# A change to a kernel

A Trainium2 kernel in raw Bass. Each change is traced through the code before it is run; then its result is given, and at the end why.

## The inputs

From the reference program:

~~~python
kernel_name = 'mk_prb_d1_jaxref_r8_336b27'
_drawn_inputs = setup_inputs
def setup_inputs(seed: int=0):
    np.random.seed(seed)
    _w = jnp.asarray
    def _L0_attn_setup():
        import jax, jax.numpy as jnp
        import numpy as np
        EPS = 1e-06
        def _rmsnorm(x, scale):
            var = jnp.mean(jnp.square(x), axis=-1, keepdims=True)
            return x * jax.lax.rsqrt(var + EPS) * scale
        key = jax.random.key(seed)
        ks = jax.random.split(key, 6)
        B, S, D, H, Dh = (2, 256, 128, 16, 64)
        x = jax.random.normal(ks[0], (B, S, D), dtype=jnp.float32)
        norm_scale = jnp.ones((D,), dtype=jnp.float32)
        wq = jax.random.normal(ks[1], (D, H, Dh), dtype=jnp.float32) / np.sqrt(D)
        wk = jax.random.normal(ks[2], (D, H, Dh), dtype=jnp.float32) / np.sqrt(D)
        wv = jax.random.normal(ks[3], (D, H, Dh), dtype=jnp.float32) / np.sqrt(D)
        w_out = jax.random.normal(ks[4], (H, Dh, D), dtype=jnp.float32) / np.sqrt(H * Dh)
        b_out = jnp.zeros((D,), dtype=jnp.float32)
        return {'x': x, 'norm_scale': norm_scale, 'wq': wq, 'wk': wk, 'wv': wv, 'w_out': w_out, 'b_out': b_out}
    _L0_attn_in = _L0_attn_setup()
    def _L0_ffn_setup():
        import jax, jax.numpy as jnp
        import numpy as np
        EMB, HID, E, TOPK = (128, 512, 8, 2)
        key = jax.random.key(seed)
        ks = jax.random.split(key, 10)
        s = 0.02
        return {'x': jax.random.normal(ks[0], (4, 256, EMB), jnp.float32), 'rw1': s * jax.random.normal(ks[1], (EMB, HID), jnp.float32), 'rb1': jnp.zeros((HID,), jnp.float32), 'rw2': s * jax.random.normal(ks[2], (HID, E), jnp.float32), 'rb2': jnp.zeros((E,), jnp.float32), 'w1': s * jax.random.normal(ks[3], (E, EMB, HID), jnp.float32), 'b1': jnp.zeros((E, HID), jnp.float32), 'w2': s * jax.random.normal(ks[4], (E, HID, EMB), jnp.float32), 'b2': jnp.zeros((E, EMB), jnp.float32)}
    _L0_ffn_in = _L0_ffn_setup()
    _d = {'L0_attn_x': _L0_attn_in['x'], 'L0_attn_norm_scale': _L0_attn_in['norm_scale'], 'L0_attn_wq': _L0_attn_in['wq'], 'L0_attn_wk': _L0_attn_in['wk'], 'L0_attn_wv': _L0_attn_in['wv'], 'L0_attn_w_out': _L0_attn_in['w_out'], 'L0_attn_b_out': _L0_attn_in['b_out'], 'L0_ffn_rw1': _L0_ffn_in['rw1'], 'L0_ffn_rb1': _L0_ffn_in['rb1'], 'L0_ffn_rw2': _L0_ffn_in['rw2'], 'L0_ffn_rb2': _L0_ffn_in['rb2'], 'L0_ffn_w1': _L0_ffn_in['w1'], 'L0_ffn_b1': _L0_ffn_in['b1'], 'L0_ffn_w2': _L0_ffn_in['w2'], 'L0_ffn_b2': _L0_ffn_in['b2']}
    _x0 = _d['L0_attn_x']
    _d['L0_attn_x'] = jax.random.normal(jax.random.fold_in(jax.random.key(seed), 1), (16, 512, 128), dtype=_x0.dtype)
    del _x0
    return _d
def setup_inputs(seed=0):
    import zlib
    import numpy as np
    out = dict(_drawn_inputs(seed))
    spreads = {'L0_attn_norm_scale': (1.0, 0.2),
     'L0_attn_b_out': (0.0, 0.1),
     'L0_ffn_rb1': (0.0, 0.277),
     'L0_ffn_rb2': (0.0, 0.1),
     'L0_ffn_b1': (0.0, 0.46),
     'L0_ffn_b2': (0.0, 0.1)}
    factors = {}
    for name, (base, spread) in spreads.items():
        noise = np.random.default_rng([zlib.crc32(name.encode()), seed]).standard_normal(out[name].shape)
        drawn = base * np.exp(spread * noise) if base else spread * noise
        out[name] = jnp.asarray(drawn.astype(out[name].dtype))
    for name, factor in factors.items():
        out[name] = (out[name] * factor).astype(out[name].dtype)
    return out
~~~

## The kernel

This version passes the check below. Parts that the changes do not touch are left out, as marked.

~~~python
import itertools
from contextlib import ExitStack
import numpy as np
import concourse.bass as bass
from concourse import mybir
F32 = mybir.dt.float32
F32R = mybir.dt.float32r
I32 = mybir.dt.int32
U32 = mybir.dt.uint32
ALU = mybir.AluOpType
ACT = mybir.ActivationFunctionType
AX = mybir.AxisListType
P = 128
D = 128
S = 512
# ... lines 16 to 18 left out
QT = S // P
E = 8
HID = 512
NC = HID // P
GB = 2 * HP
GH = 4
STEPS = 8
RING = 12
PRB = 3
BIG = 1.0e30
ROW = 132
WARM = 16
WSPLIT = 24
LOADS = "id wk0 wk1 wq0 wq1 wv0 wv1 ns r10 rb1 r2 rb2 consts tri wo bo tiles bias".split()
SEMS = (["load_" + name for name in LOADS] + """
# ... lines 34 to 44 stand in the diff
class Engine:
    def __init__(self, eng):
        self.do = eng
        self.seen = {}
    def wait_ge(self, sem, value):
        if self.seen.get(sem.name, 0) < value:
            self.do.wait_ge(sem, value)
            self.seen[sem.name] = value
class Ring:
    def __init__(self):
        self.used = 0
        self.of = {}
    def take(self, use):
# ... lines 58 to 64 stand in the diff
    TIMES = 4 * UNITS
    REGION = T + S
    NT = (2 * T) // S + E - 1
    EARLY = NB // 2
    FIRST = EARLY * GB + 11
    LAST = NB - 1
    with ExitStack() as ctx:
        def sb(name, shape, dt=F32, to=ctx):
            return to.enter_context(nc.sbuf_tensor(name, shape, dt))
        xin = sb("xin", [P, 3, QT, D])
# ... lines 75 to 78 left out
        TILES = sb("TILES", [P, NT])
# ... lines 80 to 82 left out
        WO = sb("WO", [P, HP, D])
        RB2 = sb("RB2", [P, 1])
        RB1 = sb("RB1", [P, NC])
        RB1H = sb("RB1H", [P, NC])
# ... lines 87 to 90 left out
        mv = sb("mv", [P, NB, QT, 2])
        sqi = sb("sqi", [P, 2 * QT])
        sqo = sb("sqo", [P, NB, 2 * QT])
        HR = sb("HR", [P, QT, D])
        TOK = sb("TOK", [P, NB * QT], I32)
        HF = sb("HF", [P, S])
        V4 = sb("V4", [P, 2, S // 32, 2 * DH])
        QS = sb("QS", [P, 2, GH, S // 2])
        KS = sb("KS", [P, 2, GH, S])
        PR = sb("PR", [P, PRB, 2, S])
        PT = sb("PT", [P, 2, S // 32, 32 * RING])
        NM = sb("NM", [P, 4, 2])
        junk = sb("junk", [1, 4])
        RS = sb("RS", [P, 2, 2, STEPS])
        RI = sb("RI", [P, 2, 32])
        RT = sb("RT", [P, 2, 32])
        RB = sb("RB", [P, GH, S // 2])
        OT = sb("OT", [P, GH, S // 2])
        acc = sb("acc", [P, QT, D])
# ... lines 110 to 113 left out
        IDX = sb("IDX", [P, 3, 2, QT], U32)
        BIN = sb("BIN", [P, E, 16])
        BT = sb("BT", [P, 3, 16])
        IDW = sb("IDW", [P, 4, QT, 2])
        tot = sb("tot", [1, 4, E])
        toti = sb("toti", [1, 2, E], I32)
        tix = sb("tix", [1, 3, NT])
        tic = sb("tic", [1, NT, E])
        REG = sb("REG", [1, 2 * NT + E], I32)
        with ExitStack() as routing:
            XQ = sb("XQ", [P, 2, QT, D], F32, routing)
            XR = sb("XR", [P, 3, 2, QT, ROW], F32, routing)
            XT = sb("XT", [P, 2, S], F32R, routing)
            R1 = sb("R1", [P, 2, HID], F32R, routing)
            R2 = sb("R2", [P, NC, 32], F32, routing)
            HS = sb("HS", [P, NC, S], F32, routing)
            TH = sb("TH", [P, 2, S], F32, routing)
            LG4 = sb("LG4", [P, S], F32, routing)
            RAW = sb("RAW", [P, 2, 512], F32, routing)
            SPL = sb("SPL", [P, 2, 2, 512], F32R, routing)
            PAD = sb("PAD", [P, QT, ROW], F32, routing)
        E1 = sb("E1", [P, 2, 2, 512], F32R)
        E2 = sb("E2", [P, 2, 512])
        XG = sb("XG", [P, 2, QT, ROW])
        X2 = sb("X2", [P, 2, 2, S], F32R)
# ... lines 139 to 145 stand in the diff
        w_tab = nc.dram_tensor("w_tab", (E, P, 2 * 512), F32, kind="Internal").ap()
        b_tab = nc.dram_tensor("b_tab", (E, P, 16), F32, kind="Internal").ap()
        pairs = [ctx.enter_context(nc.psum_tensor(f"pair{i}", [P, 2, 512], F32)) for i in range(4)]
        bank = [pairs[i // 2][:, i % 2, :] for i in range(8)]
        ring = Ring()
        sem = {name: ctx.enter_context(nc.semaphore("s_" + name)) for name in SEMS}
# ... lines 152 to 154 left out
        full = [P, QT, D]
        iota8, iota72, regions = (CON[:, k, :] for k in range(3))
        def side(n, of, each=16):
            return sem[f"{n}_{of % 2}"], each * (of // 2 + 1)
# ... lines 159 to 162 left out
        def place_of(g, s):
            slot = (STEPS * g + s) % RING
            return slot, sorted((STEPS * g + k) % RING for k in range(STEPS)).index(slot)
        SLOTS = sorted([FIRST + 12 * k for k in range(NT - (UNITS - FIRST // 4 - 1))] + [4 * u + 2 for u in range(FIRST // 4 + 1, UNITS)])
        PLAN = {G: [] for G in range(TIMES + 8)}
        LATE = {G: [] for G in range(TIMES + 8)}
        PLAN[FIRST - 1].append((0, "turn"))
        for i, G in enumerate(SLOTS):
            if i + 1 < NT:
                PLAN[G].append((i + 1, "turn"))
            if i:
                PLAN[G].append((i - 1, "y"))
            PLAN[G] += [(i, "h", c) for c in range(NC)]
            LATE[G + 1] += [(i, c) for c in (2, 3)]
            if i:
                PLAN[G].append((i - 1, "back"))
        PLAN[TIMES - 1].append((NT - 1, "y"))
        PLAN[TIMES].append((NT - 1, "back"))
        ADDED = {}
        ADDS = []
        for G in range(TIMES + 8):
# ... lines 184 to 198 left out
        def _(eng):
            pe = Engine(eng)
            free = {}
            def came_free(bk):
                if bk in free:
                    pe.wait_ge(*free[bk])
            def turn(bk, rows):
                for t in range(QT):
                    m = pe.do.transpose(bank[bk][:, t * P:(t + 1) * P], rows(t), idn[:])
                return m
            def turn_h(b):
# ... lines 210 to 216 left out
                turn(bk, lambda t: HR[:, t, :]).then_inc(sem["pe_hT"])
                free[bk] = sem["dve_hf"], b + 1
            def turn_x(r):
# ... lines 220 to 223 left out
                turn(bk, lambda t: XR[:, r % 3, 0, t, 0:D]).then_inc(sem["pe_xT"])
                free[bk] = sem["dve_xTs"], r + 1
            def values(g, t):
                b, f = divmod(g, 2)
                bk = ring.take(("V", g, t))
                pe.wait_ge(sem["dve_hf"], b + 1)
# ... lines 230 to 238 left out
                free[bk] = sem["act_V"], 4 * g + t + 1
            def keys(g, c):
# ... lines 241 to 243 left out
                pe.wait_ge(sem["dve_hf"], b + 1)
                pe.wait_ge(sem[f"load_wk{f}"], 16)
                came_free(bk)
                pe.do.matmul(bank[bk], WK[:, pair], HF[:], start=True, stop=True).then_inc(sem["pe_k"])
                free[bk] = sem["act_k"], 4 * g + c + 1
            def queries(u, j):
                g, half = divmod(u, 2)
                b, f = divmod(g, 2)
                bk = ring.take(("q", u, j))
                pe.wait_ge(sem["dve_hf"], b + 1)
                pe.wait_ge(sem[f"load_wq{f}"], 16)
                came_free(bk)
                for i in range(2):
                    pair = slice((GH * f + 2 * j + i) * P, (GH * f + 2 * j + i) * P + P)
                    m = pe.do.matmul(bank[bk][:, 256 * i:256 * i + 256], WQ[:, pair], HF[:, 256 * half:256 * half + 256],
                                     start=True, stop=True)
                m.then_inc(sem["pe_q"])
                free[bk] = sem["act_q"], 2 * u + j + 1
            def scores(u, s):
# ... lines 263 to 265 left out
                pe.wait_ge(sem["act_k"], 4 * g + 4)
                pe.wait_ge(sem["act_q"], 2 * u + 2)
                pe.wait_ge(sem["act_exp"], 2 * step - 2)
# ... lines 269 to 274 left out
            def weighted(u, half):
                g = u // 2
                if half == 0:
                    pe.wait_ge(sem["dve_tr"], STEPS * u + STEPS)
                    pe.wait_ge(sem["act_V"], 4 * g + 4)
# ... lines 280 to 291 left out
                if half == 1:
                    m.then_inc(sem["pe_PV"])
                    for a in range(GH):
                        free[GH + a] = sem["dve_OT"], 2 * u + a // 2 + 1
            def project_out(u):
# ... lines 297 to 303 left out
                free[bk] = sem["dve_acc"], u + 1
            def finish(b):
# ... lines 306 to 308 left out
                turn(bk, lambda t: acc[:, t, :]).then_inc(sem["pe_oT"])
                free[bk] = sem["dve_sum"], b + 1
# ... lines 311 to 333 left out
            def router(r, c):
# ... lines 335 to 340 left out
                three(pe, bank[bk], w, m).then_inc(sem["pe_r1"])
                free[bk] = sem["act_hz"], NC * r + c + 1
            def logits(r):
                bk = ring.take(("lg", r))
                pe.wait_ge(sem["pool_hs"], NC * r + NC)
# ... lines 346 to 351 left out
                free[bk] = sem["act_lgs"], r + 1
            def turn_logits(r):
                bk = ring.take(("lgT", r))
                pe.wait_ge(sem["act_lgs"], r + 1)
                pe.wait_ge(sem["load_id"], 16)
                came_free(bk)
                turn(bk, lambda t: LG4[:, t * P:(t + 1) * P]).then_inc(sem["pe_lgT"])
                free[bk] = sem["dve_gate"], 15 * r + 1
            def place(r):
# ... lines 361 to 369 left out
                free[bk] = sem["dve_at"], r + 1
            def route(G):
# ... lines 372 to 379 left out
                if r + 1 < NB and h == 7:
                    turn_x(r + 1)
            def routing(G):
                r, h = divmod(G, 8)
                if 0 < r <= NB and h == 3:
                    place(r - 1)
                if r < NB and h == 7:
                    turn_logits(r)
            def totals():
                bk = ring.take(("cnt",))
                pe.wait_ge(sem["dve_pm"], 5 * LAST + QT)
                came_free(bk)
                pe.do.matmul(bank[bk][:, 0:E], ONES[:], PM[:, LAST % 2, QT], start=True, stop=True).then_inc(sem["pe_cnt"])
                free[bk] = sem["dve_tot"], 1
            def turn_rows(i):
                bk = ring.take(("xg", i))
                pe.wait_ge(*side("rows", i))
                came_free(bk)
                turn(bk, lambda t: XG[:, i % 2, t, 0:D]).then_inc(sem["pe_xg"])
                free[bk] = sem["dve_xl"], i + 1
            def expert_in(i, c):
                bk = ring.take(("h1", i, c))
                w = [E1[:, i % 2, k, c * P:(c + 1) * P] for k in range(2)]
                m = [X2[:, i % 2, k] for k in range(2)]
                pe.wait_ge(sem["dve_xl"], i + 1)
                pe.wait_ge(*side("e1", i))
                came_free(bk)
                three(pe, bank[bk], w, m).then_inc(sem["pe_h1"])
                free[bk] = sem["act_zz"], NC * i + c + 1
            def expert_out(i):
                bk = ring.take(("w2", i))
# ... lines 411 to 431 stand in the diff
                for i, what, *c in PLAN[G]:
                    if what == "turn":
                        turn_rows(i)
                    if what == "h":
# ... lines 436 to 443 stand in the diff
            turn_h(0)
            for c in range(GH):
                keys(0, c)
                if c % 2:
                    queries(0, c // 2)
            turn_x(0)
            for G in range(TIMES + 8):
                u, k = divmod(G, 4)
                if u < UNITS:
                    scores(u, 2 * k)
                    scores(u, 2 * k + 1)
                if k < 2 and 0 < u <= UNITS:
                    weighted(u - 1, k)
                routing(G)
# ... lines 458 to 461 left out
        BANK = ring.of
        @block.vector
        def _(eng):
# ... lines 465 to 470 left out
            def variances(r):
# ... lines 472 to 476 left out
                dve.do.tensor_scalar(sqi[:, 0:QT], mv[:, r, :, 1], 1.0, 1e-5, ALU.mult, ALU.add).then_inc(sem["dve_var"])
                dve.do.tensor_scalar(sqi[:, QT:2 * QT], mv[:, r, :, 1], 1.0 + 1e-6, 1e-11, ALU.mult,
                                     ALU.add).then_inc(sem["dve_var"])
            def first_rows():
# ... lines 481 to 483 left out
                for t in range(QT):
                    dve.do.tensor_scalar(HR[:, t], xin[:, 0, t], mv[:, 0, t, 0:1], sqo[:, 0, QT + t:QT + t + 1],
                                         ALU.subtract, ALU.mult).then_inc(sem["dve_hc"])
            def full_h(b):
# ... lines 488 to 492 left out
                dve.do.tensor_scalar(HF[:], bank[BANK["hT", b]], NS[:], None, ALU.mult).then_inc(sem["dve_hf"])
            def split_x(r):
                dve.wait_ge(sem["act_xTs"], r + 1)
                dve.wait_ge(sem["pe_r1"], NC * r)
                dve.do.tensor_tensor(XT[:, 1, :], bank[BANK["xT", r]], XT[:, 0, :], ALU.subtract).then_inc(sem["dve_xTs"])
            def maxima(g, s):
                step = STEPS * g + s
                dve.wait_ge(sem["pe_S"], step + 1)
                if step >= 4:
                    dve.wait_ge(sem["act_exp"], 2 * step - 6)
                dve.do.tensor_reduce(NM[:, step % 4], pairs[s % 2][:], AX.X, ALU.max, negate=True).then_inc(sem["dve_max"])
            def turn_probs(g, s):
                step = STEPS * g + s
                slot = place_of(g, s)[0]
                dve.wait_ge(sem["act_exp"], 2 * step + 2)
                if step >= RING:
                    dve.wait_ge(sem["pe_PV"], (step - RING) // STEPS + 1)
                dve.do.transpose(PT[:].rearrange("p c k q -> p (c k) q")[:, :, 32 * slot:32 * slot + 32],
                                 PR[:, step % PRB].rearrange("p r k -> p (r k)")).then_inc(sem["dve_tr"])
            def weighted(g):
# ... lines 513 to 516 left out
                for a in (0, 2):
                    dve.do.tensor_tensor(OT[:, a:a + 2, :], pairs[2 + a // 2][:, :, 0:256], RB[:, a:a + 2, :],
                                         ALU.mult).then_inc(sem["dve_OT"])
            def denominators(g):
                dve.wait_ge(sem["act_exp"], 16 * g + 16)
# ... lines 522 to 525 left out
                dve.do.reciprocal(RI[:, g % 2, 0:2 * STEPS], RS[:, g % 2].rearrange("p r s -> p (r s)")).then_inc(sem["dve_ri"])
# ... lines 527 to 530 left out
            def project_out(u):
# ... lines 532 to 535 left out
                if part < 2:
# ... lines 537 to 539 left out
                    dve.do.tensor_scalar(dst, ps, BO[:], None, ALU.add).then_inc(sem["dve_acc"])
                else:
                    dve.wait_ge(sem["dve_acc"], u - 1)
                    dve.do.tensor_tensor(dst, ps, dst, ALU.add).then_inc(sem["dve_acc"])
            def finish(b):
# ... lines 545 to 558 left out
                dve.do.tensor_tensor(rows, ps, rows, ALU.add).then_inc(sem["dve_sum"])
# ... lines 560 to 565 left out
            def turn_logits(r):
# ... lines 567 to 570 left out
                dve.do.tensor_reduce(LG[:], parts, AX.X, ALU.add).then_inc(sem["dve_gate"])
# ... lines 572 to 579 left out
            def best(r):
# ... lines 581 to 583 left out
                if r:
                    dve.wait_ge(sem["pe_pos"], r)
                    dve.wait_ge(sem["act_tanh"], r)
# ... lines 587 to 591 left out
                dve.do.scalar_tensor_tensor(flat(code), flat(eq), -64.0, iota72, ALU.mult, ALU.add).then_inc(sem["dve_gate"])
# ... lines 593 to 597 left out
                dve.do.scalar_tensor_tensor(flat(rest), flat(one), -BIG, flat(LG[:]), ALU.mult, ALU.add).then_inc(sem["dve_gate"])
# ... lines 599 to 604 left out
            def second_place(r):
                at = 15 * r
                dve.wait_ge(sem["dve_gate"], at + 9)
                dve.do.scalar_tensor_tensor(flat(code), flat(eq), -64.0, iota72, ALU.mult, ALU.add).then_inc(sem["dve_gate"])
                dve.wait_ge(sem["dve_gate"], at + 10)
                dve.do.tensor_reduce(i1, code, AX.X, ALU.min).then_inc(sem["dve_gate"])
            def second_mask(r):
# ... lines 612 to 615 left out
                dve.do.tensor_tensor(mask, one, two, ALU.add).then_inc(sem["dve_gate"])
                dve.wait_ge(sem["dve_gate"], at + 13)
                dve.do.tensor_tensor(gap, m0, m1, ALU.subtract).then_inc(sem["dve_gate"])
            def counts(r):
                dve.wait_ge(sem["dve_gate"], 15 * r + 13)
                for t in range(QT):
                    if t or r:
                        dve.wait_ge(sem["dve_pm"], 5 * r + t)
                    else:
                        dve.wait_ge(sem["dve_pm0"], 1)
                    if r >= 2:
                        dve.wait_ge(sem["pe_pos"], r - 1)
                    dve.do.tensor_tensor(PM[:, r % 2, t + 1], PM[:, r % 2, t], mask[:, t], ALU.add).then_inc(sem["dve_pm"])
# ... lines 629 to 633 left out
            def positions(r):
                dve.wait_ge(sem["pe_pos"], r + 1)
                dve.wait_ge(sem["load_consts"], 16)
                dve.do.tensor_tensor(flat(gt[:, 6]), bank[BANK["pos", r]][:, 0:QT * E], regions, ALU.add).then_inc(sem["dve_at"])
            def place(r):
                at, picked = gt[:, 6], gt[:, 7]
                for k in range(2):
# ... lines 641 to 643 left out
                    dve.do.tensor_tensor(picked, gt[:, 2 + k], at, ALU.mult).then_inc(sem["dve_pk"])
# ... lines 645 to 647 left out
                    dve.do.tensor_reduce(gm[:, 6 + k], picked, AX.X, ALU.add).then_inc(sem["dve_row"])
# ... lines 649 to 652 left out
                    dve.wait_ge(sem["act_tanh"], r + 1)
                    dve.wait_ge(sem["pool_spare"], 1)
                    dve.do.tensor_scalar(XR[:, r % 3, k, :, D + 1], gm[:, 5], 0.5 - k, 0.5, ALU.mult,
                                         ALU.add).then_inc(sem["dve_wt"])
# ... lines 657 to 692 left out
            def totals():
# ... lines 694 to 696 left out
                ex, st, j = (tix[:, k] for k in range(3))
# ... lines 698 to 700 left out
                dve.do.tensor_copy(cnt, bank[BANK[("cnt",)]][lane, 0:E]).then_inc(sem["dve_tot"])
                dve.wait_ge(sem["dve_tot"], 1)
                dve.do.tensor_tensor(REG[:, 2 * NT:2 * NT + E], cnt, regions[lane, 0:E], ALU.add).then_inc(sem["dve_tot"])
                dve.wait_ge(sem["dve_tot"], 2)
                dve.do.tensor_scalar(toti[:, 0], cnt, float(S - 1), None, ALU.add).then_inc(sem["dve_tot"])
# ... lines 706 to 710 left out
                dve.do.tensor_tensor_scan(end, ONES[lane, 0:E], nt, 0.0, ALU.mult, ALU.add).then_inc(sem["dve_tot"])
                dve.wait_ge(sem["dve_tot"], 6)
                dve.do.tensor_tensor(cmp, i.unsqueeze(2).to_broadcast(wide_e), end.unsqueeze(1).to_broadcast(wide_e),
                                     ALU.is_gt).then_inc(sem["dve_tot"])
                dve.wait_ge(sem["dve_tot"], 7)
                dve.do.tensor_reduce(ex, cmp, AX.X, ALU.add).then_inc(sem["dve_tot"])
                dve.wait_ge(sem["dve_tot"], 8)
                dve.do.tensor_tensor(cmp, cmp, end.unsqueeze(1).to_broadcast(wide_e), ALU.mult).then_inc(sem["dve_tot"])
# ... lines 719 to 723 left out
                dve.do.tensor_scalar(j, j, float(S), -float(S), ALU.mult, ALU.add).then_inc(sem["dve_tot"])
                dve.wait_ge(sem["dve_tot"], 12)
                dve.do.scalar_tensor_tensor(REG[:, NT:2 * NT], ex, float(REGION), j, ALU.mult, ALU.add).then_inc(sem["dve_tot"])
                dve.wait_ge(sem["dve_tot"], 13)
                dve.do.tensor_scalar(REG[:, 0:NT], ex, float(E - 1), None, ALU.min).then_inc(sem["dve_tot"])
            def rows_low(i):
                dve.wait_ge(sem["act_xh"], i + 1)
                dve.wait_ge(sem["pe_h1"], NC * (i - 1))
                dve.do.tensor_tensor(X2[:, i % 2, 1], bank[BANK["xg", i]], X2[:, i % 2, 0], ALU.subtract).then_inc(sem["dve_xl"])
            def halves(i, c):
                n = i * NC + c
                dve.wait_ge(sem["act_zt"], n + 1)
                dve.wait_ge(sem["act_zz"], n + 1)
# ... lines 737 to 747 stand in the diff
                    totals()
# ... lines 749 to 760 stand in the diff
            dve.do.memset(PR[:, 2, 1, :], 1.0).then_inc(sem["dve_ones"])
            moments(0, range(QT))
            variances(0)
            first_rows()
            full_h(0)
            dve.wait_ge(sem["load_rb1"], 16)
            dve.do.tensor_scalar(RB1H[:], RB1[:], 0.5, None, ALU.mult).then_inc(sem["dve_rb1h"])
            dve.do.memset(PM[:, 0, 0], 0.0).then_inc(sem["dve_pm0"])
            split_x(0)
            for G in range(TIMES + 8):
                u, k = divmod(G, 4)
                if k == 0 and 0 < u <= UNITS:
                    denominators(u - 1)
# ... lines 774 to 781 stand in the diff
                attending(G)
                between(G)
                for i, c in LATE[G]:
                    halves(i, c)
                if u < UNITS:
                    turn_probs(u, 2 * k)
                    turn_probs(u, 2 * k + 1)
                route(G)
                if k == 2 and 0 < u <= UNITS:
# ... lines 791 to 793 left out
        def _(eng):
            act = Engine(eng)
            def weight_high(name, src, dst, c, scale):
                s = slice(c * 512, (c + 1) * 512)
                act.wait_ge(sem[f"load_{name}{c}"], 16)
                act.do.mul(dst[:, 0, s], src[:, s], scale).then_inc(sem["act_whi"])
            def keys(g, c):
                act.wait_ge(sem["pe_k"], 4 * g + c + 1)
                if g >= 2:
                    act.wait_ge(sem["pe_S"], 2 * STEPS * (g - 1))
                act.do.copy(KS[:, g % 2, c, :], bank[BANK["k", g, c]]).then_inc(sem["act_k"])
            def queries(u, j):
                act.wait_ge(sem["pe_q"], 2 * u + j + 1)
                if u >= 2:
                    act.wait_ge(sem["pe_S"], STEPS * (u - 1))
                act.do.mul(QS[:, u % 2, 2 * j:2 * j + 2, :].rearrange("p a q -> p (a q)"), bank[BANK["q", u, j]], DH ** -0.5).then_inc(sem["act_q"])
            def turn_x(r):
                act.wait_ge(sem["pe_xT"], r + 1)
                act.wait_ge(sem["pe_r1"], NC * r)
                act.do.copy(XT[:, 0, :], bank[BANK["xT", r]]).then_inc(sem["act_xTs"])
            def probs(g, s):
                step = STEPS * g + s
# ... lines 816 to 823 left out
                for r in range(2):
                    act.do.activation(PR[:, step % PRB, r, :], bank[2 * (s % 2) + r], ACT.Exp, bias=NM[:, step % 4, r:r + 1],
                                      accum_out=RS[:, g % 2, r, at:at + 1]).then_inc(sem["act_exp"])
            def values(g, t):
# ... lines 828 to 830 left out
                act.do.copy(V4[:, g % 2, 4 * t:4 * t + 4, :].rearrange("p k e -> p (k e)"), bank[BANK["V", g, t]]).then_inc(sem["act_V"])
            def logits(r):
                act.wait_ge(sem["pe_lg"], r + 1)
                act.wait_ge(sem["load_rb2"], 16)
                act.wait_ge(sem["pe_lgT"], r)
                act.do.activation(LG4[:], bank[BANK["lg", r]], ACT.Identity, bias=RB2[:], scale=0.5).then_inc(sem["act_lgs"])
# ... lines 837 to 845 stand in the diff
                    keys(g, first + 1)
                    values(g, first)
                    values(g, first + 1)
                if G < 2:
                    values(0, 2 * G)
                    values(0, 2 * G + 1)
            def router(r, c):
                ps = bank[BANK["r1", r, c]]
                act.wait_ge(sem["pe_r1"], NC * r + c + 1)
                act.wait_ge(sem["dve_rb1h"], 1)
                if c >= 2 or r:
                    act.wait_ge(sem["pool_hs"], NC * r + c - 1)
                act.do.activation(TH[:, c % 2, :], ps, ACT.Tanh, bias=RB1H[:, c:c + 1], scale=0.5).then_inc(sem["act_th"])
                act.wait_ge(sem["load_rb1"], 16)
                act.wait_ge(sem["pe_lg"], r)
                act.do.activation(HS[:, c, :], ps, ACT.Identity, bias=RB1[:, c:c + 1]).then_inc(sem["act_hz"])
            def second(r):
                act.wait_ge(sem["dve_gate"], 15 * r + 14)
                act.do.activation(gm[:, 5], gm[:, 4], ACT.Tanh, scale=0.5).then_inc(sem["act_tanh"])
            def route(G):
                r, h = divmod(G, 8)
                if r >= NB:
# ... lines 868 to 873 left out
                if r + 1 < NB and h == 7:
                    turn_x(r + 1)
            def split_raw(n):
# ... lines 877 to 879 left out
                act.do.copy(SPL[:, n % 2, 0], RAW[:, n % 2]).then_inc(sem["act_shi"])
            def splitting(G):
                n, ph = divmod(G - WSPLIT, 2)
                if ph == 0 and 0 <= n - 1 < E:
                    split_raw(n - 1)
            def rows_high(i):
                act.wait_ge(sem["pe_xg"], i + 1)
# ... lines 887 to 893 stand in the diff
                act.wait_ge(sem["pe_h1"], n + 1)
                act.wait_ge(*biases(i))
                if n >= 2:
                    act.wait_ge(sem["dve_s"], n - 1)
                act.do.activation(ZT[:, n % 2], ps, ACT.Tanh, bias=BT[:, i % 3, 8 + c:9 + c], scale=0.5).then_inc(sem["act_zt"])
# ... lines 899 to 918 stand in the diff
                keys(0, c)
                if c % 2:
                    queries(0, c // 2)
            weight_high("r1", r1_s, R1, 0, 1.0)
            turn_x(0)
            for G in range(TIMES + 8):
# ... lines 925 to 930 stand in the diff
                attending(G)
                splitting(G)
                route(G)
                experts(G)
        @block.gpsimd
        def _(eng):
# ... lines 937 to 941 left out
            def weight_low_part(src, dst, c, rank):
                s = slice(c * 512, (c + 1) * 512)
                pool.wait_ge(sem["act_whi"], rank)
                pool.do.tensor_tensor(dst[:, 1, s], src[:, s], dst[:, 0, s], ALU.subtract).then_inc(sem["pool_wlo"])
            def attention_rows(b):
                mean = mv[:, b, :, 0:1].to_broadcast(full)
                rr = sqo[:, b, QT:2 * QT].unsqueeze(2).to_broadcast(full)
# ... lines 949 to 954 left out
                pool.do.tensor_tensor(HR[:], HR[:], rr, ALU.mult).then_inc(sem["pool_hr"])
            def routed_rows(r):
                mean = mv[:, r, :, 0:1].to_broadcast(full)
                rx = sqo[:, r, 0:QT].unsqueeze(2).to_broadcast(full)
                a, c = (XR[:, r % 3, k, :, 0:D] for k in range(2))
# ... lines 960 to 967 left out
                pool.do.tensor_tensor(a, c, rx, ALU.mult).then_inc(sem["pool_xr"])
                pool.wait_ge(sem["pool_xr"], 2 * r + 1)
                pool.do.tensor_tensor(c, c, rx, ALU.mult).then_inc(sem["pool_xr"])
# ... lines 971 to 974 left out
            def finish(b):
                if EARLY <= b < LAST:
                    for t in range(QT):
# ... lines 978 to 980 left out
                        pool.do.indirect_dma_start(
                            out, bass.IndirectOffsetOnAxis(ap=TOK[:, b * QT + t:b * QT + t + 1].bitcast(U32), axis=0),
                            xin[:, b % 3, t, :], None, compute_op=ALU.add).then_inc(sem["sadd"], 16)
# ... lines 984 to 991 left out
            def attending(G):
# ... lines 993 to 995 left out
                if h == (1 if b else 7) and b + 1 < NB:
                    attention_rows(b + 1)
            def router(r, c):
                pool.wait_ge(sem["act_th"], NC * r + c + 1)
                pool.wait_ge(sem["act_hz"], NC * r + c + 1)
                pool.do.tensor_tensor(TH[:, c % 2, :], TH[:, c % 2, :], HS[:, c, :], ALU.mult).then_inc(sem["pool_tz"])
                pool.wait_ge(sem["pool_tz"], NC * r + c + 1)
                pool.do.tensor_tensor(HS[:, c, :], HS[:, c, :], TH[:, c % 2, :], ALU.add).then_inc(sem["pool_hs"])
            def scatter(r, part, behind):
                for (k, t), start in zip(list(itertools.product(range(2), range(QT)))[part], behind):
                    pool.wait_ge(sem["dve_gate"], 15 * r + 15)
                    pool.wait_ge(sem["pool_tok"], 2 * r + 2)
                    pool.wait_ge(sem["pool_xr"], 2 * r + 2)
                    if start:
                        pool.wait_ge(sem["dve_max"], start)
                    pool.do.indirect_dma_start(
                        slots, bass.IndirectOffsetOnAxis(ap=IDX[:, r % 3, k, t:t + 1], axis=0), XR[:, r % 3, k, t, :],
# ... lines 1013 to 1020 stand in the diff
                    router(r, 2 * h - 4)
                    router(r, 2 * h - 3)
                if r + 1 < NB:
                    if h == 6:
                        power(r + 1)
                        routed_rows(r + 1)
                if r and h in (6, 7):
                    scatter(r - 1, slice(4 * h - 24, 4 * h - 20), [2 * G + 1] * 4)
            def splitting(G):
                n, ph = divmod(G - WSPLIT, 2)
                if ph == 0 and 0 <= n - 1 < E:
                    n -= 1
                    pool.wait_ge(sem["act_shi"], n + 1)
# ... lines 1034 to 1037 left out
            def notes(i):
# ... lines 1039 to 1041 left out
                pool.do.tensor_copy(IDW[:, i % 4], XG[:, i % 2, :, D:D + 2]).then_inc(sem["pool_idw"])
            def add_rows(i, start):
                pool.wait_ge(sem["dve_ys"], i + 1)
# ... lines 1045 to 1047 left out
                for t in range(QT):
                    pool.do.indirect_dma_start(
                        out, bass.IndirectOffsetOnAxis(ap=IDW[:, i % 4, t, 0:1].bitcast(U32), axis=0), YS[:, i % 2, t, :], None,
                        compute_op=ALU.add).then_inc(sem["sadd"], 16)
            def experts(G):
                if G % 4 == 2 and G > 2:
                    for i, what, *c in PLAN[G - 3]:
# ... lines 1055 to 1063 left out
            pool.do.memset(XR[:].rearrange("p a k t d -> p (a k t) d")[:, :, D:ROW], 0.0).then_inc(sem["pool_spare"])
            routed_rows(0)
            weight_low_part(r1_s, R1, 0, 1)
            pool.do.memset(PAD[:], 0.0).then_inc(sem["pool_pad0"])
            pool.wait_ge(sem["pool_pad0"], 1)
            pool.do.iota(PAD[:, :, D:D + 1].bitcast(I32), [[P, QT], [0, 1]], base=T, channel_multiplier=1).then_inc(sem["pool_pad"])
            pool.do.iota(TOK[:], [[P, NB * QT]], base=0, channel_multiplier=1).then_inc(sem["pool_TOK"])
            for G in range(TIMES + 8):
                attending(G)
                if G == 10:
                    pool.wait_ge(sem["load_bias"], 16)
                    pool.do.tensor_scalar(BIN[:, :, 8:16], BIN[:, :, 0:8], 0.5, None, ALU.mult).then_inc(sem["pool_bhalf"])
# ... lines 1076 to 1079 left out
        def _(eng):
# ... lines 1081 to 1097 left out
            def spread(u):
# ... lines 1099 to 1102 left out
                for c in range(4):
                    sp.do.dma_start(l_rows[u % 2][c], RT[32 * c:32 * c + 2 * STEPS, u % 2]).then_inc(done, 16)
# ... lines 1105 to 1107 left out
                for r in range(2):
                    sp.do.dma_start(RB[DH * r:DH * r + DH], l_rows[u % 2][:, STEPS * r:STEPS * r + STEPS].rearrange("c s q -> c (s q)")
                                    .unsqueeze(0).to_broadcast([DH, GH, S // 2])).then_inc(sem[f"RB_{u % 2}"], 16)
# ... lines 1111 to 1121 left out
            def starting(G):
# ... lines 1123 to 1126 left out
                if G == 13:
                    sp.wait_ge(sem["pool_pad0"], 1)
                    sp.do.dma_start(out[T:T + S].rearrange("(t p) d -> p t d", p=P), PAD[:, :, 0:D]).then_inc(sem["spare_out"], 16)
                if 14 <= G < 14 + E - 1:
                    k = G - 14
                    sp.wait_ge(sem["pool_pad"], 1)
                    sp.do.dma_start(slots[E * REGION + k * S:E * REGION + (k + 1) * S].rearrange("(t p) d -> p t d", p=P),
                                    PAD[:]).then_inc(sem["pads"], 16)
                if G == 22:
                    sp.do.dma_start(out[EARLY * S:T], x[EARLY * S:T]).then_inc(sem["base"], 16)
            def splitting(G):
                n, ph = divmod(G - WSPLIT, 2)
                if ph == 0 and 0 <= n < E:
                    src = w1[:, n * 512:(n + 1) * 512]
# ... lines 1141 to 1151 left out
            def pads(ex):
# ... lines 1153 to 1155 left out
                r = sp.do.value_load(REG[:, 2 * NT + ex:2 * NT + ex + 1], min_val=0, max_val=E * REGION - S)
                sp.do.dma_start(slots[bass.ds(r, S)].rearrange("(t p) d -> p t d", p=P), PAD[:]).then_inc(sem["pads"], 16)
            def fetch_rows(i):
                sp.wait_ge(sem["pads"], 16 * (2 * E - 1))
                if i >= 2:
                    sp.wait_ge(sem["pe_xg"], i - 1)
                    sp.wait_ge(sem["pool_idw"], i - 1)
                row = sp.do.value_load(REG[:, NT + i:NT + i + 1], min_val=0, max_val=E * REGION + (E - 2) * S)
                sp.do.dma_start(XG[:, i % 2], slots[bass.ds(row, S)].rearrange("(t p) d -> p t d", p=P)).then_inc(sem[f"rows_{i % 2}"], 16)
# ... lines 1165 to 1167 left out
                scattered()
            def fetch_in(i):
                routed()
                sp.wait_ge(*side("tab", E - 1))
                sp.wait_ge(*side("tab", E - 2))
                sp.wait_ge(sem["b_tab"], 16)
# ... lines 1174 to 1184 stand in the diff
                    sp.wait_ge(sem["pe_w2"], i - 1)
                ex = sp.do.value_load(REG[:, i:i + 1], min_val=0, max_val=E - 1)
                sp.do.dma_start(E2[:, i % 2], w2[bass.ds(ex, 1)].rearrange("a p c -> p (a c)")).then_inc(sem[f"e2_{i % 2}"], 16)
            def counting(G):
                k = G - 8 * NB
                if 4 <= k < 8:
# ... lines 1191 to 1197 left out
            def experts(G):
                for i, what, *c in PLAN[G]:
                    if what == "h" and c[0] == 0:
                        if i + 1 < NT:
                            fetch_in(i + 1)
                        fetch_out(i)
                        if i + 2 < NT:
# ... lines 1205 to 1207 left out
            load("id", idn[:], ident)
            for c in range(2):
                cols = slice(c * 512, (c + 1) * 512)
                load(f"wk{c}", WK[:, cols], wk[:, cols])
                load(f"wq{c}", WQ[:, cols], wq[:, cols])
                if c == 0:
                    load("ns", NS[:], ns)
                load(f"wv{c}", WV[:, cols], wv[:, cols])
            load("r10", r1_s, rw1)
            load_q(1)
            load("rb1", RB1[:], rb1)
# ... lines 1219 to 1227 left out
            load("bias", BIN[:, :, 0:8], bias.rearrange("e p c -> p e c"))
            for G in range(TIMES + 8):
                u, k = divmod(G, 4)
                if k == 0 and 0 < u <= UNITS:
# ... lines 1232 to 1242 left out
                if r < NB and h == 6:
                    sp.wait_ge(sem["dve_max"], 2 * G + 1)
                    load_q(r + 2)
            for k in range(2):
                sp.wait_ge(sem[f"rrow_{k}"], 64 * (UNITS // 2))
# ... lines 1248 to 1255 left out
            sp.wait_ge(sem["sadd"], ADDED[ADDS[-1][0]])
def arrange(a):
    f = np.ascontiguousarray
    x = a["L0_attn_x"]
    T = x.shape[0] * x.shape[1]
    nt = (2 * T) // S + E - 1
# ... lines 1262 to 1268 stand in the diff
        "wk": f(a["L0_attn_wk"].reshape(D, H * DH)),
        "wv": f(a["L0_attn_wv"].reshape(D, H * DH)),
        "wout": f(a["L0_attn_w_out"].reshape(HP, P, D).transpose(1, 0, 2).reshape(P, HP * D)),
        "ns": f(a["L0_attn_norm_scale"].reshape(D, 1)),
        "bout": f(a["L0_attn_b_out"].reshape(D, 1)),
        "rw1": f(a["L0_ffn_rw1"]),
        "rb1": f(a["L0_ffn_rb1"].reshape(NC, P).T),
        "rw2": f(np.pad(a["L0_ffn_rw2"].reshape(NC, P, E).transpose(1, 0, 2), ((0, 0), (0, 0), (0, 32 - E))).reshape(P, NC * 32)),
# ... lines 1277 to 1283 stand in the diff
    }
def kernel(**inputs):
    import concourse.bacc as _bacc
    from concourse.bass_utils import run_bass_kernel_spmd as _run
    shape = inputs["L0_attn_x"].shape
    arrays = arrange({k: np.asarray(v) for k, v in inputs.items()})
    nc = _bacc.Bacc("TRN2", target_bir_lowering=False, num_devices=1)
    args = [nc.dram_tensor(f"in_{n}", v.shape, F32, kind="ExternalInput").ap() for n, v in arrays.items()]
    args.append(nc.dram_tensor("out_0", (shape[0] * shape[1] + S, D), F32, kind="ExternalOutput").ap())
    block_kernel(nc, *args)
    r = _run(nc, [{f"in_{n}": v for n, v in arrays.items()}], core_ids=[0])
    return np.asarray(r.results[0]["out_0"])[:shape[0] * shape[1]].reshape(shape)
~~~

## The check

Each version is built for the chip and then run in the instruction-level simulator with its race detector on. The run must end, and the outputs must be finite and agree with the reference within bounds. A version can fail by a data race, a semaphore race, a deadlock, NaN or inf, wrong values, a read of memory that it has not written, or a refusal by the build. The simulator fills memory that was never written with NaN and refuses most reads of bytes that still belong to an earlier tile. The race detector takes semaphore waits and drains, with what follows from them, as order. Queue order serves between TensorE's matmuls and transposes, except in the row-tile case below; on another engine it does not order a compute instruction's write after an earlier compute instruction's read, whatever the distance. It also counts as data races, when nothing orders them, two engines on one PSUM bank and 32-partition quadrant, reads included; two matmuls from different row tiles of one tiling mode into one bank and quadrant; and two Pool instructions in which different Q7 cores both read or both write the same 16 partitions, the cores being counted from each operand's start partition. A wait on an engine's compute instruction covers its earlier compute instructions. Most reads of SBUF or PSUM bytes last written under another tensor's name are refused, padding included.

## Change 1, to the kernel above

~~~diff
--- before.py
+++ after.py
@@ -34,11 +34,11 @@
     x_0 x_1 x_2 xq_0 xq_1 raw_0 raw_1 tab_0 tab_1 b_tab spare_out pads base rrow_0 rrow_1 RB_0 RB_1 st_0 st_1 st_2 again
     rows_0 rows_1 e1_0 e1_1 e2_0 e2_1 bt_0 bt_1 bt_2 sadd sc_0 sc_1 sc_2
     pe_warm pe_hT pe_V pe_k pe_q pe_S pe_PV pe_OP pe_oT pe_xT pe_r1 pe_lg pe_lgT pe_pos pe_cnt pe_xg pe_h1
-    pe_w2 pe_yT
+    pe_w2
     dve_junk dve_one dve_ri0 dve_ones dve_bn dve_mv dve_var dve_hc dve_xTs dve_max dve_tr
     dve_OT dve_ri dve_rt dve_acc dve_sum dve_gate dve_pm dve_at dve_pk dve_row dve_to dve_wt dve_tot
-    dve_xl dve_s dve_ys dve_rb1h dve_pm0 dve_hf
-    act_whi act_xTs act_V act_k act_q act_exp act_th act_hz act_tanh act_shi act_xh act_lgs act_zt act_zz act_ye
+    dve_xl dve_s dve_y dve_ys dve_rb1h dve_pm0 dve_hf
+    act_whi act_xTs act_V act_k act_q act_exp act_th act_hz act_tanh act_shi act_xh act_lgs act_zt act_zz
     pool_half pool_pow pool_wlo pool_slo pool_hc pool_hr pool_xc pool_xr pool_tok pool_spare pool_tz pool_hs pool_bhalf
     pool_pad0 pool_pad pool_TOK pool_idw
 """.split())
@@ -58,7 +58,7 @@
         self.of[use] = GH + self.used % GH
         self.used += 1
         return self.of[use]
-def block_kernel(nc, x, wq, wk, wv, wout, ns, bout, rw1, rb1, rw2, rb2, w1, w2, bias, ident, tri, consts, out):
+def block_kernel(nc, x, wq, wk, wv, wout, ns, bout, rw1, rb1, rw2, rb2, w1, w2, bias, brows, ident, tri, consts, out):
     T = x.shape[0]
     NB = T // S
     UNITS = 4 * NB
@@ -139,7 +139,7 @@
         HH = sb("HH", [P, 2, NC, S])
         ZZ = sb("ZZ", [P, 4, S])
         ZT = sb("ZT", [P, 2, S])
-        YT = sb("YT", [P, S])
+        B2 = sb("B2", [P, 3, D])
         YS = sb("YS", [P, 2, QT, D])
         l_rows = nc.dram_tensor("l_rows", (2, GH, 2 * STEPS, 32), F32, kind="Internal").ap()
         slots = nc.dram_tensor("slots", (E * REGION + (E - 1) * S, ROW), F32, kind="Internal").ap()
@@ -411,21 +411,12 @@
                 pe.wait_ge(sem["dve_s"], NC * i + NC)
                 pe.wait_ge(*side("e2", i))
                 came_free(bk)
-                for c in range(NC):
-                    m = pe.do.matmul(bank[bk], E2[:, i % 2, c * P:(c + 1) * P], HH[:, i % 2, c], start=(c == 0), stop=(c == NC - 1))
+                for t in range(QT):
+                    for c in range(NC):
+                        m = pe.do.matmul(bank[bk][:, t * P:(t + 1) * P], HH[:, i % 2, c, t * P:(t + 1) * P],
+                                         E2[:, i % 2, c * P:(c + 1) * P], start=(c == 0), stop=(c == NC - 1))
                 m.then_inc(sem["pe_w2"])
-                free[bk] = sem["act_ye"], i + 1
-            def give_back(i):
-                if i == NT - 1:
-                    bk = 0
-                    ring.of["yT", i] = 0
-                    pe.wait_ge(sem["act_exp"], 2 * STEPS * UNITS)
-                else:
-                    bk = ring.take(("yT", i))
-                    came_free(bk)
-                pe.wait_ge(sem["act_ye"], i + 1)
-                turn(bk, lambda t: YT[:, t * P:(t + 1) * P]).then_inc(sem["pe_yT"])
-                free[bk] = sem["dve_ys"], i + 1
+                free[bk] = sem["dve_y"], i + 1
             def experts(G):
                 if G == EARLY * GB + 3:
                     totals()
@@ -436,8 +427,6 @@
                         expert_in(i, c[0])
                     if what == "y":
                         expert_out(i)
-                    if what == "back":
-                        give_back(i)
             pe.wait_ge(sem["dve_ones"], 1)
             for k in range(WARM):
                 pe.do.matmul(bank[3][:, 0:256], PR[:, 2, 1, 0:P], PR[:, 2, 1, 0:256], start=True, stop=True).then_inc(sem["pe_warm"])
@@ -737,11 +726,15 @@
                 dve.wait_ge(sem["pe_w2"], i - 1)
                 dve.do.scalar_tensor_tensor(HH[:, i % 2, c], ZT[:, n % 2], 1.0, ZZ[:, n % 4], ALU.add, ALU.mult).then_inc(sem["dve_s"])
             def give_back(i):
-                dve.wait_ge(sem["pe_yT"], i + 1)
-                dve.wait_ge(sem["pool_idw"], i + 1)
+                dve.wait_ge(sem["pe_w2"], i + 1)
+                dve.wait_ge(sem[f"bt_{i % 3}"], 32 * (i // 3 + 1))
                 if i >= 2:
                     dve.wait_ge(sem["sadd"], ADDED["sadd", i - 2])
-                dve.do.tensor_tensor(YS[:, i % 2], bank[BANK["yT", i]].rearrange("p (t d) -> p t d", t=QT),
+                dve.do.scalar_tensor_tensor(YS[:, i % 2], bank[BANK["w2", i]].rearrange("p (t d) -> p t d", t=QT), 0.5,
+                                            B2[:, i % 3].unsqueeze(1).to_broadcast(full), ALU.mult, ALU.add).then_inc(sem["dve_y"])
+                dve.wait_ge(sem["dve_y"], i + 1)
+                dve.wait_ge(sem["pool_idw"], i + 1)
+                dve.do.tensor_tensor(YS[:, i % 2], YS[:, i % 2],
                                      IDW[:, i % 4, :, 1:2].to_broadcast(full), ALU.mult).then_inc(sem["dve_ys"])
             def experts(G):
                 if G == EARLY * GB + 3:
@@ -749,12 +742,10 @@
                 for i, what, *c in PLAN[G]:
                     if what == "turn":
                         rows_low(i)
+                    if what == "y":
+                        give_back(i)
                     if what == "h" and c[0] < 2:
                         halves(i, c[0])
-            def returning(G):
-                for i, what, *c in PLAN[G]:
-                    if what == "back":
-                        give_back(i)
             dve.do.memset(junk[:], 0.5).then_inc(sem["dve_junk"])
             dve.do.memset(ONES[:], 1.0).then_inc(sem["dve_one"])
             dve.do.memset(RI[:], 0.0).then_inc(sem["dve_ri0"])
@@ -774,8 +765,6 @@
                 turned(G)
                 if k == 2 and 0 < u <= UNITS:
                     weighted(u - 1)
-                if G:
-                    returning(G - 1)
                 if u < UNITS:
                     maxima(u, 2 * k)
                     maxima(u, 2 * k + 1)
@@ -837,9 +826,6 @@
             def attending(G):
                 b, h = divmod(G, GB)
                 u, k = divmod(G, 4)
-                if k == 2 and u + 1 < UNITS:
-                    queries(u + 1, 0)
-                    queries(u + 1, 1)
                 g, first = u // 2 + 1, u % 2 * 2
                 if k == 3 and g < 2 * NB:
                     keys(g, first)
@@ -887,7 +873,7 @@
                 act.wait_ge(sem["pe_h1"], NC * (i - 1))
                 act.do.copy(X2[:, i % 2, 0], bank[BANK["xg", i]]).then_inc(sem["act_xh"])
             def biases(i):
-                return sem[f"bt_{i % 3}"], 16 * (i // 3 + 1)
+                return sem[f"bt_{i % 3}"], 32 * (i // 3 + 1)
             def expert_in(i, c):
                 n = i * NC + c
                 ps = bank[BANK["h1", i, c]]
@@ -899,20 +885,12 @@
                 if n >= 4:
                     act.wait_ge(sem["dve_s"], n - 3)
                 act.do.activation(ZZ[:, n % 4], ps, ACT.Identity, bias=BT[:, i % 3, c:c + 1]).then_inc(sem["act_zz"])
-            def expert_out(i):
-                act.wait_ge(sem["pe_w2"], i + 1)
-                act.wait_ge(*biases(i))
-                act.wait_ge(sem["pe_yT"], i)
-                act.do.activation(YT[:], bank[BANK["w2", i]], ACT.Identity, bias=BT[:, i % 3, NC:NC + 1],
-                                  scale=0.5).then_inc(sem["act_ye"])
             def experts(G):
                 for i, what, *c in PLAN[G]:
                     if what == "turn":
                         rows_high(i)
                     if what == "h":
                         expert_in(i, c[0])
-                    if what == "y":
-                        expert_out(i)
             act.wait_ge(sem["dve_junk"], 1)
             act.do.activation(junk[:, 1:2], junk[:, 0:1], ACT.Exp)
             for c in range(GH):
@@ -925,6 +903,9 @@
                 u, k = divmod(G, 4)
                 if u < UNITS:
                     probs(u, 2 * k)
+                    if k == 2 and u + 1 < UNITS:
+                        queries(u + 1, 0)
+                        queries(u + 1, 1)
                     probs(u, 2 * k + 1)
                 if G % 8 == 3 and 0 < G // 8 <= NB:
                     second(G // 8 - 1)
@@ -1013,8 +994,8 @@
                         None).then_inc(sem[f"sc_{r % 3}"], 16)
             def route(G):
                 r, h = divmod(G, 8)
-                if r == NB and h == 6:
-                    scatter(r - 1, slice(0, 8), [2 * G + 1] * 8)
+                if r == NB and h == 4:
+                    scatter(r - 1, slice(0, 8), [0] * 8)
                 if r >= NB:
                     return
                 if h in (2, 3):
@@ -1174,11 +1155,13 @@
                 if i >= 2:
                     sp.wait_ge(sem["pe_h1"], NC * (i - 1))
                 if i >= 3:
-                    sp.wait_ge(sem["act_ye"], i - 2)
+                    sp.wait_ge(sem["act_zz"], NC * (i - 2))
+                    sp.wait_ge(sem["dve_y"], i - 2)
                 ex = sp.do.value_load(REG[:, i:i + 1], min_val=0, max_val=E - 1)
                 sp.do.dma_start(E1[:, i % 2].rearrange("p a c -> p (a c)").bitcast(F32),
                                 w_tab[bass.ds(ex, 1)].rearrange("a p c -> p (a c)")).then_inc(sem[f"e1_{i % 2}"], 16)
                 sp.do.dma_start(BT[:, i % 3], b_tab[bass.ds(ex, 1)].rearrange("a p c -> p (a c)")).then_inc(sem[f"bt_{i % 3}"], 16)
+                sp.do.dma_start(B2[:, i % 3], brows[bass.ds(ex, 1)].to_broadcast([P, D])).then_inc(sem[f"bt_{i % 3}"], 16)
             def fetch_out(i):
                 routed()
                 if i >= 2:
@@ -1262,7 +1245,6 @@
     lane = np.tile(np.arange(E, dtype=np.float32), QT)
     consts = np.concatenate([lane, lane + 64, lane * (T + S), np.arange(1, nt + 1, dtype=np.float32)])
     b1 = a["L0_ffn_b1"].reshape(E, NC, P).transpose(0, 2, 1)
-    b2 = a["L0_ffn_b2"].reshape(E, P, 1)
     return {
         "x": f(x.reshape(-1, D)),
         "wq": f(a["L0_attn_wq"].reshape(D, H * DH)),
@@ -1277,7 +1259,8 @@
         "rb2": f(np.pad(a["L0_ffn_rb2"].reshape(E, 1), ((0, P - E), (0, 0)))),
         "w1": f(a["L0_ffn_w1"].transpose(1, 0, 2).reshape(D, E * HID)),
         "w2": f(a["L0_ffn_w2"].reshape(E, NC, P, D).transpose(0, 2, 1, 3).reshape(E, P, NC * D)),
-        "bias": f(np.concatenate([b1, b2, np.zeros((E, P, 3), np.float32)], 2)),
+        "bias": f(np.concatenate([b1, np.zeros((E, P, 4), np.float32)], 2)),
+        "brows": f(a["L0_ffn_b2"].reshape(E, D)),
         "ident": np.eye(P, dtype=np.float32),
         "tri": np.triu(np.ones((P, P), np.float32), 1),
         "consts": f(np.tile(consts, (P, 1))),
~~~

### Trace

1. The diff, hunk by hunk.
- SEMS: `pe_yT` and `act_ye` go, `dve_y` comes. The total falls by one.
- `block_kernel` gains `brows`.
- `YT` [P,512] F32 (2048 B) goes, `B2` [P,3,128] F32 (1536 B) comes.
- PE `expert_out`: `HH` slices become stationary, `E2` slices moving, four column groups in one bank, bank freed by `dve_y`. PE `give_back` and its ring take go.
- DVE `give_back`: reads bank `w2`, scales by 0.5, adds `B2`, then multiplies by `IDW`. It moves from `returning` to `experts`, at "y".
- ACT: `queries` moves between two `probs`; `biases` counts 32; `expert_out` goes.
- Pool: the last `scatter` moves from h=6 to h=4, with starts 0.
- SP `fetch_in`: waits `act_zz` and `dve_y`, and adds a `B2` load on `bt_*`.
- `arrange`: b2 leaves `bias` and becomes `brows` (E,D).

2. Numbers. T=8192, NB=16, UNITS=64, TIMES=256, GB=16, EARLY=8, FIRST=139, NT=32+7=39. `SLOTS` is 10 values 139..247 by 12 and 29 values 142..254 by 4: 139, 142, 146, 150, 151, 154, ..., 246, 247, 250, 254. Item i has its "y" at SLOTS[i+1]; item 38 has it at G=255.

3. Arithmetic of the new product. Each matmul gives out[p, d] = sum over hidden of `HH[:, c, t*P+p]` times `E2[:, c*P+d]`, at columns t*128+d. The old path put [d, t*128+p] in the bank and transposed each block, which lands on the same [p, t, d]. `XG` rows are "(t p)", so token and partition agree. Bias: `HH` is (1+tanh)·z, so 0.5 restores it. `ps * 0.5 + B2` equals the old `scale=0.5` plus bias. `B2` holds b2 along the free dimension on all partitions, which is right for rows by token.

4. Do four groups with `start=(c == 0)` in one bank damage each other? The PSUM page of the Trainium skill says that a first matmul clears bits over the whole bank, not data. Group t is finished at c=3 before group t+1 starts, so cleared bits touch no open sum. N=128, 512 columns in all, one bank. Both operands are F32 in SBUF.

5. DVE operands: `scalar_tensor_tensor` has one PSUM input and one SBUF input, all starting at partition 0. `B2[:, i % 3].unsqueeze(1).to_broadcast(full)` is [P,1,D] to [P,4,D]. The output is F32 in SBUF. The second operation is elementwise in place, after `dve.wait_ge(sem["dve_y"], i + 1)`, so the read-after-write is ordered.

6. Reuse of `YS[:, i % 2]`: the first write at i=2 waits `ADDED["sadd", 0]`; the Pool read waits `dve_ys` i+1, the second operation. No half-made row can leave.

7. The bank: `free[bk] = sem["dve_y"], i + 1` names exactly the operation that reads PSUM. `BANK["w2", i]` exists through `ring.take(("w2", i))`. The multiply does not touch PSUM. Removing a take shifts the rotation, but `came_free` follows the bank by number. The special use of bank 0 at the end vanishes together with its reader.

8. `B2` and `bt_*`. Item 0 gives `bt_0` 16+16=32 and item 3 gives 64; readers wait 32*(i//3+1). Can item i's increments mix with item i-3's? `fetch_in(i)` waits `act_zz` NC*(i-2), meaning all four chunks of item i-3, whose ACT instructions follow the wait on `bt`. It also waits `dve_y` i-2, give_back(i-3), which also follows its wait. Both readers of `BT` and `B2` are done and both waits have passed. For i=3 the values are 4 and 1. The two DMAs share a semaphore, but only the full 32 is used. `brows[bass.ds(ex, 1)]` is [1,128] in DRAM, broadcast to [128,128]; a source may repeat.

9. Does the moved DVE `give_back` deadlock? At G=151 it handles item 3: it needs `pe_w2` 4, and PE needs `dve_s` 16. Chunks 2 and 3 of item 3 are in LATE[151], which runs before `turn_probs` in the DVE loop. The call of DVE `experts(G)` is in left-out lines; no printed line after `split_x(0)` and before `route(G)` shows it, so it falls after LATE unless an unseen helper calls it. At G=255, LATE[255] holds item 38's last chunks, likewise before.

10. PE order within a slot is turn, y, h; DVE order is `rows_low`, `give_back`, `halves`. DVE already had to wait in that place for `pe_h1` through ACT, and PE issues that after `expert_out`. So the DVE wait on `pe_w2` asks for nothing later on PE than `halves(i, 0)` already did.

11. `sadd` for i-2: at G=154 item 4 needs item 2's adds, with "back" at 150. Pool issue positions for k=2 slots are left out. The old place was before `maxima` of G+1, the new one after `maxima` of G, so any `dve_max` start met before is met now. The last item moves from G=257 to 255 and needs item 36, with "back" at 250; all 512 `dve_max` are done by then. `pool_idw` i+1 comes from notes on rows turned two slots earlier.

12. SP: `fetch_in(i+1)` at SLOTS[i] waits `dve_y` i-1, produced at SLOTS[i-1]. For i+1=3 that is G=142 against 146. The printed lines close no cycle.

13. ACT `queries(u+1)` now precedes `probs(u, 5)`. Does PE need `probs(u, 5)` before those queries? `scores(u, 5)` needs `act_exp` 2*(8u+5)-2, i.e. through step 8u+3. `scores(u, 6)` needs step 8u+4, already issued. The banks after `weighted` are freed by `dve_OT`, issued on DVE before `maxima`, not behind `turn_probs`. A danger would be PE waiting on `dve_acc` of the same G ahead of the queries; the PE call order is in left-out lines. `QS` reuse waits `pe_S` STEPS*u, so scores of unit u-1 have finished reading that half.

14. Pool `scatter(15)` at G=132: waits `dve_gate` 240, `pool_tok` 32, `pool_xr` 32. The last routed rows are issued at G=118, and `route` does no other work for r>=NB. The DVE gate needs `second(15)` (ACT, G=131) and PE place(15) (G=131). Starts of 0 drop a `dve_max` wait that only paced the DMAs; the data waits stay. No printed Pool work at 133 or 134 feeds DVE's place.

15. Removed waits: `pe_yT` guarded `YT`, which is gone; `act_ye` guarded `BT` and bank w2, now covered by `act_zz` and `dve_y`. `BT` column 4 is no longer read.

16. Weighing: no fault follows from the printed lines. The riskiest new access is the `B2` read against its reload, closed by `sp.wait_ge(sem["dve_y"], i - 2)`. The leftover risk is a cycle through unseen call order around the moved `queries` or `give_back`. The forecast is that the version should pass.

Verdict before the run: it passes the check (chance of passing: 80 in 100).

### Result

The version failed with a data race.

~~~text
RaceCondition: Single-core race (core 0)
READ(PAD) without proper synchronization with prior op WRITE(B2) that updates s_bt_0 to 32, but this READ only waited on s_bt_0 >= 0. Both are SDMA packets (numbered per (queue, engine) ring, over the whole run, in the order their producers registered them): prior is packets on HWDGE queue of SP (qSPDynamicHW) engines 0,1,2,3,4,5,6,7,8,9,10,11,12,13,14,15 (#281 on engine 0); current is packets on HWDGE queue of SP (qSPDynamicHW) engines 0,1,2,3,4,5,6,7,8,9,10,11,12,13,14,15 (#282 on engine 0): same ring (engine 0), but no packet from #281 up to (not including) #282 carries DMB, and a bit on th [cut]
Prior Instruction I-30044 :  SP DMACopy out=[dt.float32@B2_set:[[384, 128], [1, 128]], R64[SP_bcreg0_lo:SP_bcreg0_hi]] in=[dt.float32@in_brows_set:R[SP_tmp_30042][[0, 128], [1, 128]], R64[SP_bcreg0_lo:SP_bcreg0_hi]] queue=qSPDynamicHW mode=Copy oob_is_err=True cce_op=AluOpType.bypass single_packet=False ant_dge_precooked=True  update:S[s_bt_0]+=16
Current Instruction I-30058 :  SP DMACopy out=[dt.float32@slots_set:R[SP_tmp_30056][[132, 128], [16896, 4], [1, 132]], R64[SP_bcreg1_lo:SP_bcreg1_hi]] in=[dt.float32@PAD_set:[[528, 128], [132, 4], [1, 132]], R64[SP_bcreg1_lo:SP_bcreg1_hi]] queue=qSPDynamicHW mode=Copy oob_is_err=True cce_op=AluOpType.bypass single_packet=False ant_dge_precooked=True  update:S[s_pads]+=16
~~~

## Trying a fix

The message says that the DMA filling `B2` (`s_bt_0` to 32, item 0) and a later DMA reading `PAD` into `slots` touch common bytes without order; its tail is cut. `PAD` belongs to `routing`, whose space the expert tensors reuse. From the region's start `PAD` occupies bytes 52096-54208. `E1` through `ZT` take 53376 bytes, so change 1's `B2 = sb("B2", [P, 3, D])` begins inside it. `YT` stood there too, but ACT wrote it after the experts' rows arrived, hence after `sp.wait_ge(sem["pads"], 16 * (2 * E - 1))`. `fetch_in(0)` writes `B2` before that, likely from a left-out caller. `B2` needs bytes that `PAD` never owned. Allocating it after `YS` supplies them; waiting in `fetch_in` instead would reorder loads against the remaining `pads` calls.

~~~diff
--- before.py
+++ after.py
@@ -140,6 +140,6 @@
         ZZ = sb("ZZ", [P, 4, S])
         ZT = sb("ZT", [P, 2, S])
+        YS = sb("YS", [P, 2, QT, D])
         B2 = sb("B2", [P, 3, D])
-        YS = sb("YS", [P, 2, QT, D])
         l_rows = nc.dram_tensor("l_rows", (2, GH, 2 * STEPS, 32), F32, kind="Internal").ap()
         slots = nc.dram_tensor("slots", (E * REGION + (E - 1) * S, ROW), F32, kind="Internal").ap()
~~~

`B2` moves to bytes 57472-59008, past the routing tensors' end at 54208; the total is unchanged. `YS` now begins at 53376 and overlaps `PAD`, but its first write follows `pe_w2`, `dve_s`, `act_zt`, `pe_h1` and the rows fetched after all 15 `pads` DMAs. `ZT[:, 1]` already overlapped `PAD` and was written earlier on that chain. What remains is a second fault hidden behind this early stop, in the moved `queries`, `give_back` or `scatter`. Chance of passing: 80 in 100.

The patched version passed the check.

The pass confirms that `B2` lay on live `PAD` bytes. It shows nothing of a chip, on which the patched version was not run. The swap cures the fault, adds no wait and keeps the whole change. What it gives up is that `YS[:, 0]` now overlaps `PAD` and rests on the `pads` chain. "Waiting in `fetch_in` instead would reorder loads" is wrong: a wait reorders nothing. The full `pads` count there would block SP before it issues the remaining copies.

## Why change 1 failed

The rule that decides the case is in the Trainium skill's page on DMA: within one ring a later DMA's read is not ordered after an earlier DMA's write, and only the full completion count orders them. Order alone would not have been enough here, because the filler rows must still hold their own values when they are copied.

Before the change the 240 counts that `fetch_rows` waits for stood ahead of every write laid over `PAD`. `B2` was the first to be written by a load that does not wait for them.

On a chip. The results could be harmed, wherever `B2` lands before a `PAD` copy reads. Slot 0 covers `PAD` elements 320 to 447, including 392 and 393, the token index and weight of the t=2 filler rows, and the index is later used as an `out` offset.

The trace in hindsight. Step 8 stopped short. What it says of the reload holds, but it asked only whether `B2` collides with its own reload and was content with "Both readers of `BT` and `B2` are done". Step 16 repeated this, naming `sp.wait_ge(sem["dve_y"], i - 2)` as the closing line, though that wait is absent for i < 3, where the fault lies. Step 1 had the sizes (2048 B out, 1536 B in), but no step asked what the bytes held before `E1` was allocated over `routing`. The assumption was that a buffer in `YT`'s place inherits its safety, although the first writer changed from ACT, late in the chain, to an SP DMA near the head of it.

The printed shapes give the overlap. `fetch_in` for i = 0 waits only through `routed()`, `tab` and `b_tab`, while `fetch_rows` carries the `pads` wait explicitly. The order of the calls is in left-out lines, so the lines supported a suspicion and not the finding "no fault follows from the printed lines". Step 15 listed what `act_ye` and `pe_yT` protected but missed that `YT`'s writer also stood behind `pads`. The pass of the patched version bears out steps 9 and 13, which found no deadlock in the moved calls.

To carry over. When a change moves or replaces a buffer laid over a closed allocation scope, or makes its first write come from another place, add up the offsets, name the older tensors under it, and find what orders the first write after their last accesses, such as a completion wait or a chain that rests on one. Where nothing does, give the buffer other bytes or add that order.
